# A change to a kernel

A Trainium2 kernel in raw Bass. Each change is traced through the code before it is run; then its result is given, and at the end why.

## The inputs

The reference program's inputs, by name, type and shape:

~~~text
x: float32 [1250, 1024]
src: int32 [40000]
dst: int32 [40000]
L0_gnn_rms_w: float32 [1024]
L0_gnn_W_down: float32 [1024, 256]
L0_gnn_Wl: float32 [256, 256]
L0_gnn_Wr: float32 [256, 256]
L0_gnn_att: float32 [4, 64]
L0_gnn_W_up: float32 [256, 1024]
L0_mix_Wq: float32 [1024, 1024]
L0_mix_bq: float32 [1024]
L0_mix_Wk: float32 [1024, 1024]
L0_mix_bk: float32 [1024]
L0_mix_Wv: float32 [1024, 1024]
L0_mix_bv: float32 [1024]
L0_mix_Wo: float32 [1024, 1024]
L0_mix_bo: float32 [1024]
L0_ffn_gate_w: float32 [512, 1024]
L0_ffn_up_w: float32 [512, 1024]
L0_ffn_down_w: float32 [1024, 512]
L0_ffn_s_in: float32 [1]
L0_ffn_s_in_down: float32 [1]
~~~

## The kernel

This version passes the check below. Parts that the changes do not touch are left out, as marked.

~~~python
import math
from contextlib import ExitStack
import concourse.bass as bass
from concourse import mybir
ALU = mybir.AluOpType
ACT = mybir.ActivationFunctionType
AX = mybir.AxisListType
F32 = mybir.dt.float32
BF16 = mybir.dt.bfloat16
I32 = mybir.dt.int32
U8 = mybir.dt.uint8
P = 128
N = 1250
E = 40000
D = 1024
HID = 256
H = 4
DH = HID // H
MR = DH + 1
HR = DH + 2
SLOPE = 0.2
ROW = H * HR
I = 512
C = 10
NC = N // C
KB = D // P
R = 6
RPC = 9
SLOTS = R * RPC
LAST = C * RPC - 1
PAD = 64
DG_HI, DG_LO = 40, 32
TC = E // NC
PIECES = 4
TP = TC // PIECES
NEG = -1.0e30
LN_EPS = 1e-5
RMS_EPS = 1e-6
FP4_MAX, FP8_MAX = 6.0, 448.0
QB = 16
SCALE = (D // 16) ** -0.5
EXPONENT = 0x7F800000
TIE_UP = 1.0 + 2.0 ** -22
HALF = 512
NH2 = N // 5
GRAM_AT, GROUP_US = 115.0, {"gram": 9.0, "p0": 4.0, "base": 7.7}
FIRST_ROUND_US, ROUND_US = 206.0, 8.6
GRAM = ([(m, 1) for m in range(4)] + [(m, 0) for m in range(4)] + [(m, 1) for m in range(4, 8)]
        + [(m, 0) for m in range(4, 8)])
def product_groups():
    g = []
    for n in range(5):
        g += [("hid", 2 * n, "act"), ("hid", 2 * n + 1, "act")]
    g += [("lr", c, "act") for c in range(C)] + [("lin", 0, "act")]
    for kind, eng in (("gram", "act"), ("p", "dve"), ("kv", "dve"), ("t1", "act"), ("t2", "act")):
        if kind == "p":
            g.append(("p0", 0, "dve"))
        g += [(kind, i, eng) for i in range(16)]
    g += [("bias", 0, "dve"), ("bias", 1, "dve")] + [("base", i, "act") for i in range(2 * C)]
    return g
def gps_layer(nc, x, src, dst, rms_w, w_down, wl, wr, att, w_up, wq, bq, wk_t, bk, wv_t, bv,
# ... lines 62 to 69 left out
    with ExitStack() as ctx:
        def sb(name, shape, dt=F32):
            return ctx.enter_context(nc.sbuf_tensor(name, shape, dt))
        def ps(name, shape, dt=F32):
            return ctx.enter_context(nc.psum_tensor(name, shape, dt))
        def sem(name):
            return ctx.enter_context(nc.semaphore(name))
        msg_table = nc.dram_tensor("msg_table", (N, ROW), F32, kind="Internal").ap()
        src_table = nc.dram_tensor("src_table", (1, E + PAD), I32, kind="Internal").ap()
        csr_dram = nc.dram_tensor("csr_dram", (2, DG_HI * DG_LO), F32, kind="Internal").ap()
        gu_dram = nc.dram_tensor("gu_dram", (P, KB, D), BF16, kind="Internal").ap()
        dn_dram = nc.dram_tensor("dn_dram", (P, 4, D), BF16, kind="Internal").ap()
# ... lines 82 to 94 left out
        round_mem = sb("round_mem", [P, 4 * (R + 1) * ROW + SLOTS * H + R * HID])
        xg = [round_mem[0:NC, i * (R + 1) * ROW:(i + 1) * (R + 1) * ROW].rearrange("p (j f) -> p j f", j=R + 1)
              for i in range(4)]
        m0 = 4 * (R + 1) * ROW
# ... lines 99 to 102 left out
        prod_mem = round_mem[:, 7872:]
        acc_sb = sb("acc_sb", [NC, C, ROW])
        z = sb("z", [NC, 3, R + 1, H])
        pz = sb("pz", [NC, 2, R + 1, H])
        idx = sb("idx", [NC, C, SLOTS], I32)
        unused = sb("unused", [NC, C, SLOTS], U8)
# ... lines 109 to 117 left out
        stats = sb("stats", [NC, 2, 6])
        rstd = sb("rstd", [NC, C])
        rrms = sb("rrms", [NC, C])
        small = sb("small", [NC, C])
        less_mean = sb("less_mean", [NC, C])
        minus_half = sb("minus_half", [NC, C])
        colsum = sb("colsum", [P, KB])
        p0_sb = sb("p0_sb", [P, KB])
# ... lines 126 to 153 left out
        tail_x_in = [sem("tail_x_in0"), sem("tail_x_in1")]
        wt_out = [sem("wt_out0"), sem("wt_out1")]
        stored = sem("stored")
        neigh_in = sem("neigh_in")
        xg_in = [sem(f"xg_in{i}") for i in range(4)]
        pool_const = sem("pool_const")
        pool_step = sem("pool_step")
        dve_step = sem("dve_step")
        act_step = sem("act_step")
        stats_done = sem("stats_done")
        rstd_done = sem("rstd_done")
        xhat_done = sem("xhat_done")
        wd_scaled, watt_done = sem("wd_scaled"), sem("watt_done")
        xt_tp, xt_taken = sem("xt_tp"), sem("xt_taken")
        digits_done, hist_read = sem("digits_done"), sem("hist_read")
        tot_done, off_done, csr_done = sem("tot_done"), sem("off_done"), sem("csr_done")
        flag_in, flag_all = sem("flag_in"), sem("flag_all")
        order_done, over_done = sem("order_done"), sem("over_done")
        sort_const, sort_count, sort_sum, sort_row, sort_part, sort_place, sort_src, sort_pick, sort_put, sorted_src = (
            sem(f"sort_{k}") for k in ("const", "count", "sum", "row", "part", "place", "src", "pick", "put", "done"))
        sort_dve, over_tick = sem("sort_dve"), sem("over_tick")
        over_edge, over_near, over_idx, over_xg, over_z, over_e, over_dve = (
            sem(f"over_{k}") for k in ("edge", "near", "idx", "xg", "z", "e", "dve"))
        start_done, idx_done = sem("start_done"), sem("idx_done")
        acc_full = sem("acc_full")
        acc_taken = {"act": sem("acc_taken_act"), "dve": sem("acc_taken_dve")}
        w_quantized = sem("w_quantized")
        wmax_done, gmax_done = sem("wmax_done"), sem("gmax_done")
        w_scaled, w_spread, w_rounded = sem("w_scaled"), sem("w_spread"), sem("w_rounded")
        q_scaled, q_spread, q_rounded = sem("q_scaled"), sem("q_spread"), sem("q_rounded")
        h_scaled, h_spread, h_rounded = sem("h_scaled"), sem("h_spread"), sem("h_rounded")
        wq_done, wq_tp, wq_taken = sem("wq_done"), sem("wq_tp"), sem("wq_taken")
        colsum_done = sem("colsum_done")
        lin_done = sem("lin_done")
        z_done, e_done, mul_done, sum_done = sem("z_done"), sem("e_done"), sem("mul_done"), sem("sum_done")
        acc_zeroed = sem("acc_zeroed")
        gnn_norm = sem("gnn_norm")
        gt_tp, gt_taken = sem("gt_tp"), sem("gt_taken")
        base_done = sem("base_done")
        ln2_done = sem("ln2_done")
        x2_full, x2_done = sem("x2_full"), sem("x2_done")
        stats2_done, rstd2_done = sem("stats2_done"), sem("rstd2_done")
        q_done, q_tp, q_taken = sem("q_done"), sem("q_tp"), sem("q_taken")
        gu_full, silu_done, hid_done = sem("gu_full"), sem("silu_done"), sem("hid_done")
        h_done, h_tp, h_taken = sem("h_done"), sem("h_tp"), sem("h_taken")
        down_full, y_done = sem("down_full"), sem("y_done")
        base = xhat
        ones_row = wslot[0][0:1, 2560:2560 + P]
        bias_row = wslot[0][0:1, 2560 + P:2560 + P + D]
        wup_sb = big_a[:, 0:2 * D].rearrange("p (k d) -> p k d", k=2)
        x_tile = [big_a[0:NC, (2 + i) * D:(3 + i) * D] for i in range(2)]
        ln2 = [big_a[0:NC, (4 + i) * D:(5 + i) * D] for i in range(2)]
        qa = big_a[0:NC, 6 * D:7 * D]
        silu = [big_a[0:NC, 7 * D + i * I:7 * D + (i + 1) * I] for i in range(2)]
        tail_mem = xhat_t[:, :, :].rearrange("p k n -> p (k n)")
        hidden = tail_mem[0:NC, 0:I]
        q_bf = [tail_mem[0:NC, (1 + i) * I:(2 + i) * I].bitcast(BF16) for i in range(2)]
        q_t = [tail_mem[:, (3 + i) * I:(4 + i) * I].bitcast(BF16).rearrange("p (k n) -> p k n", k=KB) for i in range(2)]
        h_bf = [tail_mem[0:NC, 5 * I + i * 256:5 * I + (i + 1) * 256].bitcast(BF16) for i in range(2)]
        h_t = [tail_mem[:, 6 * I + i * 256:6 * I + (i + 1) * 256].bitcast(BF16).rearrange("p (k n) -> p k n", k=4)
               for i in range(2)]
        gnn_tr = tail_mem[:, 7 * I:7 * I + 2 * N].rearrange("p (k n) -> p k n", k=2)
        tail_qs = tail_mem[0:NC, 7 * I + 2 * N:7 * I + 2 * N + 9 * 64].rearrange("p (a b) -> p a b", a=9)
        q_factors = [(tail_qs[:, 2 * i], tail_qs[:, 2 * i + 1]) for i in range(2)]
        h_factors = [(tail_qs[:, 4, 32 * i:32 * (i + 1)], tail_qs[:, 5, 32 * i:32 * (i + 1)]) for i in range(2)]
        gnn_out = [xr_sb[:, c, 0:HID] for c in range(C)]
        wgu_sb = wslot[1][:, :].bitcast(BF16).rearrange("p (k d) -> p k d", k=KB)
# ... lines 221 to 250 left out
        before = m_mem[0:NC, 1600:1600 + NC]
# ... lines 252 to 278 left out
        def view(n, d=HALF):
            return wslot[n % 2][:, :].rearrange("p (k d) -> p k d", d=d)
        block = ctx.enter_context(nc.Block())
        def turned_after(i):
            return [4 + i] if i < 4 else [3 + i] if 5 <= i <= 8 else []
        @block.sync
        def _(sp):
# ... lines 286 to 293 left out
            sp.dma_start(wlr_sb[:, :, HID:2 * HID], wr.rearrange("(k p) d -> p k d", p=P)).then_inc(gnn_w_in, 16)
            with nc.allow_non_contiguous_dma(reason="columns of small vectors"):
                for v, to in ((rms_w, rms_col), (bv, bv_col), (bq, bq_col)):
                    sp.dma_start(to[:], v.rearrange("(k p) -> p k", p=P)).then_inc(consts_in, 16)
            sp.dma_start(att_sb[:, :, 0:DH], att.unsqueeze(0).to_broadcast([P, H, DH])).then_inc(consts_in, 16)
            sp.dma_start(s_in_bc[:, 0:1], s_in.rearrange("(a b) -> a b", a=1).to_broadcast([P, 1])).then_inc(consts_in, 16)
            sp.dma_start(s_in_bc[:, 1:2], s_in_down.rearrange("(a b) -> a b", a=1).to_broadcast([P, 1])).then_inc(consts_in, 16)
            sp.dma_start(view(0, D), uses[0][1]).then_inc(w_in[0], 16)
            sp.wait_ge(hist_read, PIECES)
            sp.dma_start(view(1, D), uses[1][1]).then_inc(w_in[1], 16)
            for q in range(12):
# ... lines 305 to 312 left out
                if q == 4:
                    sp.wait_ge(acc_taken["act"], taken[index_of["lin", 0]])
                    sp.dma_start(msg_table.rearrange("(c p) f -> p c f", p=NC), acc_sb[:]).then_inc(table_out, 16)
                    sp.wait_ge(w_quantized, 1)
                    sp.dma_start(view(2), uses[2][1]).then_inc(w_in[0], 16)
# ... lines 318 to 330 left out
            sp.wait_ge(acc_full, index_of["gram", 15] + 1)
            sp.dma_start(bv_bc, bv.rearrange("(a d) -> a d", a=1).to_broadcast([P, D])).then_inc(vb_in, 16)
            sp.dma_start(bk_bc, bk.rearrange("(a d) -> a d", a=1).to_broadcast([P, D])).then_inc(vb_in, 16)
            for n in range(5, 11):
                sp.wait_ge(acc_full, read_by[n - 2])
# ... lines 336 to 353 left out
        def _(pool):
            steps = [0]
            def step(ins):
                steps[0] += 1
                ins.then_inc(pool_step, 1)
                pool.wait_ge(pool_step, steps[0])
            def by_block(to, factor, n):
                nb = n // QB
                v = to.rearrange("p (b i) -> p b i", i=QB)
                return nc.gpsimd.tensor_tensor(v, v, factor.unsqueeze(2).to_broadcast([to.shape[0], nb, QB]), ALU.mult)
            def enter_piece(q):
                pool.wait_ge(w_scaled, q + 1)
                by_block(wslot[(q // 4) % 2][:, (q % 4) * D:(q % 4 + 1) * D], w_factors[q % 2][1], D).then_inc(w_spread, 1)
            def leave_piece(q):
                pool.wait_ge(w_rounded, q + 1)
                by_block(wq_bf[q % 2], w_factors[q % 2][0], D).then_inc(wq_done, 1)
            def largest_weight(n):
                pool.wait_ge(wmax_done, n + 1)
                nc.gpsimd.partition_all_reduce(gmax[:, n:n + 1], wmax[:], P, bass.bass_isa.ReduceOp.max).then_inc(gmax_done, 1)
# ... lines 373 to 380 left out
            nc.gpsimd.iota(node_i, pattern=[[NC, C]], base=0, channel_multiplier=1).then_inc(pool_const, 1)
            nc.gpsimd.memset(minus_half[:], -0.5).then_inc(pool_const, 1)
            nc.gpsimd.memset(ones32, 1.0).then_inc(pool_const, 1)
            nc.gpsimd.memset(acc_sb[:], 1.0).then_inc(pool_const, 1)
            nc.gpsimd.memset(tick[:], 1.0).then_inc(over_tick, 1)
            pool.wait_ge(over_tick, 1)
# ... lines 387 to 390 left out
            pool.wait_ge(stats_done, 1)
            nc.gpsimd.tensor_tensor(rstd[:], small[:], minus_half[:], ALU.pow).then_inc(rstd_done, 1)
            pool.wait_ge(consts_in, 96)
            pool.wait_ge(gnn_w_in, 48)
            nc.gpsimd.tensor_tensor(wd_sb, wd_sb, rms_col[:].unsqueeze(2).to_broadcast([P, KB, HID]),
                                    ALU.mult).then_inc(wd_scaled, 1)
            pool.wait_ge(stats_done, 2)
            nc.gpsimd.tensor_tensor(rrms[:], small[:], minus_half[:], ALU.pow).then_inc(rstd_done, 1)
            pool.wait_ge(flag_in, 1)
            nc.gpsimd.partition_all_reduce(flags_all[:, 0:1], flags[:, 0:1], P, bass.bass_isa.ReduceOp.max).then_inc(flag_all, 1)
# ... lines 401 to 411 left out
            with pool.If(unordered > 0):
# ... lines 413 to 419 left out
                pool.wait_ge(sort_count, 2)
                pool.dma_start(is_node, csr_dram[0, 0:N].unsqueeze(0).to_broadcast([NC, N])).then_inc(sort_row, 16)
                pool.wait_ge(sort_place, 1)
                pool.wait_ge(sort_src, 16)
# ... lines 424 to 442 left out
            pool.wait_ge(table_out, 16)
            rounds_over = pool.value_load(flags_i[0:1, 1:2], min_val=0, max_val=E)
            with pool.If(rounds_over > 0):
                pool.wait_ge(wq_tp, 12)
                with pool.Fori(0, rounds_over) as r:
                    for c in range(C):
                        pool.wait_ge(over_tick, r * (2 * C) + (2 * c + 1))
                        pool.wait_ge(over_edge, r * C + (c + 1))
                        nc.gpsimd.tensor_tensor(tick[:, 1:2], tick[:, 1:2], tick[:, 1:2], ALU.mult).then_inc(over_tick, 1)
                        pool.indirect_dma_start(near_i, None, src_table, bass.IndirectOffsetOnAxis(edge_i, 1)).then_inc(over_near, 16)
                        pool.wait_ge(over_tick, r * (2 * C) + (2 * c + 2))
                        pool.wait_ge(over_idx, r * C + (c + 1))
                        nc.gpsimd.tensor_tensor(tick[:, 1:2], tick[:, 1:2], tick[:, 1:2], ALU.mult).then_inc(over_tick, 1)
                        for j in range(R):
                            pool.indirect_dma_start(xg[0][:, j, :], None, msg_table,
                                                    bass.IndirectOffsetOnAxis(idx_over[:, j:j + 1], 0)).then_inc(over_xg, 16)
                pool.wait_ge(over_done, 1)
            def add_x(c):
                if c < C:
                    if c == 0:
                        pool.wait_ge(acc_taken["act"], count["act"])
                    pool.wait_ge(tail_x_in[c % 2], 16 * (c // 2 + 1))
                    nc.gpsimd.tensor_tensor(base[:, c, :], base[:, c, :], x_tile[c % 2], ALU.add).then_inc(base_done, 1)
            def complete(g):
                c, r = divmod(g, RPC)
                if r == 0:
                    if g >= 1:
                        pool.wait_ge(lin_done, g)
                    step(nc.gpsimd.tensor_scalar(beside, unused[:, c, :].unsqueeze(2).to_broadcast([NC, SLOTS, H]), NEG, None, ALU.mult))
                    step(nc.gpsimd.tensor_tensor(beside, beside, xr_sb[:, c, DH:H * MR:MR].unsqueeze(1).to_broadcast([NC, SLOTS, H]), ALU.add))
                pool.wait_ge(xg_in[g % 4], 16 * R * (g // 4 + 1))
                lin = xg[g % 4][:, 0:R, DH:ROW:HR]
                nc.gpsimd.tensor_tensor(lin, lin, beside[:, r * R:(r + 1) * R, :], ALU.add).then_inc(lin_done, 1)
            for g in range(C * RPC):
                c, r = divmod(g, RPC)
                if g == LAST - 1:
                    add_x(0)
                if g == 1:
                    pool.wait_ge(wq_tp, 12)
                if g >= 4:
                    pool.wait_ge(sum_done, g - 3)
                for j in range(R):
                    pool.indirect_dma_start(xg[g % 4][:, j, :], None, msg_table,
                                            bass.IndirectOffsetOnAxis(idx[:, c, r * R + j:r * R + j + 1], 0)).then_inc(xg_in[g % 4], 16)
                if g >= 1:
                    complete(g - 1)
            complete(LAST)
            add_x(1)
            for k in range(-1, C + 1):
                c = k + 1
                if c < C:
                    pool.wait_ge(stats2_done, c + 1)
                    step(nc.gpsimd.tensor_tensor(rstd[:, c:c + 1], small[:, c:c + 1], minus_half[:, 0:1], ALU.pow))
                    nc.gpsimd.tensor_tensor(less_mean[:, c:c + 1], less_mean[:, c:c + 1], rstd[:, c:c + 1],
                                            ALU.mult).then_inc(rstd2_done, 1)
                if 0 <= k - 1 < C:
                    pool.wait_ge(h_scaled, k)
                    by_block(hidden, h_factors[(k - 1) % 2][1], I).then_inc(h_spread, 1)
                if c < C:
                    pool.wait_ge(q_scaled, c + 1)
                    by_block(ln2[c % 2], q_factors[c % 2][1], D).then_inc(q_spread, 1)
                if 0 <= k - 1 < C:
                    pool.wait_ge(h_rounded, k)
                    by_block(h_bf[(k - 1) % 2], h_factors[(k - 1) % 2][0], I).then_inc(h_done, 1)
                add_x(k + 3)
                if c < C:
                    pool.wait_ge(q_rounded, c + 1)
                    by_block(q_bf[c % 2], q_factors[c % 2][0], D).then_inc(q_done, 1)
        @block.tensor
        def _(pe):
            done = [0]
            def group(kind, i, products):
                n = index_of[kind, i]
                assert n == done[0]
                done[0] += 1
                if n >= 4:
                    pe.wait_ge(acc_taken[groups[n - 4][2]], taken[n - 4])
                for o, a, b, first, last in products:
                    if first is None:
                        mm = nc.tensor.transpose(o(acc[:, n % 4, :]), a, b)
                    else:
                        mm = nc.tensor.matmul(o(acc[:, n % 4, :]), a, b, start=first, stop=last)
                mm.then_inc(acc_full, 1)
            def count_receivers(q):
                pe.wait_ge(digits_done, q + 1)
                hi, lo = one_hot[q % 2]
                for t in range(TP):
                    mm = nc.tensor.matmul(hist_ps, hi[:, t, :], lo[:, t, :],
                                          start=(q == 0 and t == 0), stop=(q == PIECES - 1 and t == TP - 1))
                mm.then_inc(hist_read, 1)
            pe.wait_ge(pool_const, 1)
# ... lines 534 to 555 left out
            def turn_weights(first, last):
                for q in range(first, last):
                    pe.wait_ge(wq_done, q + 1)
                    if q >= 2:
                        pe.wait_ge(wq_taken, q - 1)
                    for k in range(KB):
                        mm = nc.tensor.transpose(tpb[:, q % 2, k * P:(k + 1) * P], wq_bf[q % 2][:, k * P:(k + 1) * P], identb[:])
                    mm.then_inc(wq_tp, 1)
# ... lines 564 to 588 left out
            for i in range(16):
                m, h = GRAM[i]
                if i < 12:
                    group("gram", i, [(lambda a: a, xhat[:, c, m * P:(m + 1) * P], xhat[:, c, h * HALF:(h + 1) * HALF],
                                       c == 0, c == C - 1) for c in range(C)])
                else:
                    if i == 12:
                        pe.wait_ge(acc_taken["act"], taken[index_of["gram", 3]])
# ... lines 597 to 638 left out
            def turn_attention(c):
                if c >= 2:
                    pe.wait_ge(gt_taken, c - 1)
                pe.wait_ge(gnn_norm, c + 1)
                for k in range(2):
                    mm = nc.tensor.transpose(tp[:, c % 2, k * NC:(k + 1) * NC], gnn_out[c][:, k * P:(k + 1) * P], ident[0:NC, 0:NC])
                mm.then_inc(gt_tp, 1)
# ... lines 646 to 648 left out
            def up(c):
                if c >= 1:
                    pe.wait_ge(x2_done, c)
                else:
                    pe.wait_ge(acc_taken["act"], count["act"])
                pe.wait_ge(gt_taken, c + 1)
                for h in range(2):
                    for k in range(2):
                        mm = nc.tensor.matmul(acc[0:NC, h, :], gnn_tr[:, k, c * NC:(c + 1) * NC],
                                              wup_sb[:, k, h * HALF:(h + 1) * HALF], start=(k == 0), stop=(k == 1))
                mm.then_inc(x2_full, 1)
            def turn_q(c):
                pe.wait_ge(q_done, c + 1)
                if c >= 1:
                    pe.wait_ge(q_taken, c)
                for k in range(KB):
                    mm = nc.tensor.transpose(tpb[:, 0, k * P:k * P + NC], q_bf[c % 2][:, k * P:(k + 1) * P], identb[0:NC, 0:NC])
                mm.then_inc(q_tp, 1)
            def gate_up(c):
                pe.wait_ge(q_taken, c + 1)
                if c >= 1:
                    pe.wait_ge(hid_done, c)
                for h in range(2):
                    for k in range(KB):
                        mm = nc.tensor.matmul(acc[0:NC, 2 + h, :], q_t[c % 2][:, k, 0:NC], wgu_sb[:, k, h * HALF:(h + 1) * HALF],
                                              start=(k == 0), stop=(k == KB - 1))
                mm.then_inc(gu_full, 1)
# ... lines 676 to 705 left out
        for n in range(index_of["gram", 0], len(groups)):
            kind, i, _ = groups[n]
            at = max(at, freed.get(n - 4, 0))
            if i == 0 and kind in ("p", "kv", "t1", "t2", "base"):
                at = max(at, freed[n - 1])
            at += GROUP_US.get(kind, 6.9) if kind != "gram" or i < 12 else 2.0
            if kind == "gram" and i < 9:
                freed[n] = at + 1.5
                continue
            round_of[n] = max(0, math.ceil((at - FIRST_ROUND_US) / ROUND_US))
            freed[n] = max(at, FIRST_ROUND_US + round_of[n] * ROUND_US) + 1.5
        def due(engine, g):
            return [n for n in round_of if groups[n][2] == engine
                    and (round_of[n] == g if g is not None else round_of[n] >= C * RPC)]
        def gt_round(c):
            return max((c + 1) * RPC + 2, 1 + max(g for g in range(C * RPC + 1) if due("act", g if g < C * RPC else None)))
        @block.scalar
        def _(act):
            def normalize(c):
                act.wait_ge(rstd2_done, c + 1)
                if c >= 2:
                    act.wait_ge(q_done, c - 1)
                nc.scalar.activation(ln2[c % 2], base[:, c, :], ACT.Identity, scale=rstd[:, c:c + 1],
                                     bias=less_mean[:, c:c + 1]).then_inc(ln2_done, 1)
            def take_attention(c):
                act.wait_ge(gt_tp, c + 1)
                nc.scalar.copy(gnn_tr[:, :, c * NC:(c + 1) * NC],
                               tp[:, c % 2, 0:2 * NC].rearrange("p (k n) -> p k n", k=2)).then_inc(gt_taken, 1)
            def piece(q):
                act.wait_ge(wq_tp, q + 1)
                if q >= 2:
                    act.wait_ge(wt_out[q % 2], 16 * (q // 2))
                if q < 8:
                    nc.scalar.copy(wt_stage[q % 2], tpb[:, q % 2, :]).then_inc(wq_taken, 1)
                else:
                    nc.scalar.copy(wt_stage[q % 2].rearrange("p (i j o) -> p j i o", i=4, j=2),
                                   tpb[:, q % 2, :].rearrange("p (j i o) -> p j i o", i=4, j=2)).then_inc(wq_taken, 1)
            def take(n):
# ... lines 744 to 751 left out
                elif kind == "lr":
                    if i == 0:
                        act.wait_ge(rstd_done, 2)
                        act.wait_ge(pool_const, 7)
                    nc.scalar.activation(acc_sb[:, i, :].rearrange("p (h d) -> p h d", d=HR)[:, :, 0:DH],
                                         a[0:NC, 0:HID].rearrange("p (h d) -> p h d", d=DH), ACT.Copy, scale=rrms[:, i:i + 1])
                    nc.scalar.activation(xr_sb[:, i, :].rearrange("p (h d) -> p h d", d=MR)[:, :, 0:DH],
                                         a[0:NC, HID:2 * HID].rearrange("p (h d) -> p h d", d=DH), ACT.Copy,
                                         scale=rrms[:, i:i + 1]).then_inc(t, 1)
                elif kind == "lin":
                    for c in range(C):
                        b = 2 * H * c
                        nc.scalar.activation(acc_sb[:, c, DH:ROW:HR], a[0:NC, b:b + H], ACT.Copy, scale=rrms[:, c:c + 1])
                        ins = nc.scalar.activation(xr_sb[:, c, DH:H * MR:MR], a[0:NC, b + H:b + 2 * H], ACT.Copy,
                                                   scale=rrms[:, c:c + 1])
                    ins.then_inc(t, 1)
                elif kind == "gram":
                    m, h = GRAM[i]
# ... lines 770 to 772 left out
                elif kind == "t2":
                    mb, nb = divmod(m, 2)
                    if i == 15:
                        nc.scalar.activation(ones_row, ident[0:1, :], ACT.Identity, scale=0.0, bias=1.0)
                    nc.scalar.activation(mat_a[:, 4 * h + mb, nb * HALF:(nb + 1) * HALF], a, ACT.Copy, scale=SCALE).then_inc(t, 1)
                elif kind == "base":
                    c, h = divmod(i, 2)
# ... lines 780 to 789 left out
                    take(index_of["hid", c])
            piece(0)
            for c in range(C):
                take(index_of["lr", c])
            take(index_of["lin", 0])
            for q in range(1, 4):
                piece(q)
            for i in range(9):
                take(index_of["gram", i])
                for q in turned_after(i):
                    piece(q)
            handled = {index_of["gram", i] for i in range(9)}
            act.wait_ge(order_done, 2)
            rounds_over = act.value_load(flags_i[0:1, 1:2], min_val=0, max_val=E)
            with act.If(rounds_over > 0):
                with act.Fori(0, rounds_over) as r:
                    for c in range(C):
                        act.wait_ge(over_z, r * C + (c + 1))
                        nc.scalar.activation(pz[:, 0], z[:, 0], ACT.Exp).then_inc(over_e, 1)
                act.wait_ge(over_done, 1)
            for g in range(C * RPC):
                c, r = divmod(g, RPC)
                for n in due("act", g):
                    if n not in handled:
                        take(n)
                for i in range(C - 1):
                    if gt_round(i) == g:
                        take_attention(i)
                if g == LAST - 1:
                    normalize(0)
                act.wait_ge(z_done, g + 1)
                nc.scalar.activation(pz[:, g % 2], z[:, g % 3], ACT.Exp).then_inc(e_done, 1)
                act.wait_ge(e_done, g + 1)
                for j in range(R + 1):
                    if j == R and g >= 1:
                        act.wait_ge(sum_done, g)
                    for h in range(H):
                        cols = slice(h * HR, (h + 1) * HR)
                        of = xg[g % 4][:, j, cols] if j < R else acc_sb[:, c, cols]
                        ins = nc.scalar.activation(xg[g % 4][:, j, cols], of, ACT.Copy, scale=pz[:, g % 2, j, h:h + 1])
                ins.then_inc(mul_done, 1)
            assert not due("act", None) and gt_round(C - 2) < LAST - 2
            for k in range(-1, C + 1):
                if k == 0:
                    take_attention(C - 1)
                if 1 <= k + 1 < C:
                    normalize(k + 1)
                c = k
                if 0 <= c < C:
                    act.wait_ge(gu_full, c + 1)
                    if c >= 2:
                        act.wait_ge(hid_done, c - 1)
                    nc.scalar.activation(silu[c % 2], acc[0:NC, 2, :], ACT.Silu, scale=cscale[0:NC, 0:1]).then_inc(silu_done, 1)
                c = k - 1
                if 0 <= c < C:
                    act.wait_ge(h_tp, c + 1)
                    if c >= 2:
                        act.wait_ge(down_full, c - 1)
                    nc.scalar.copy(h_t[c % 2][:, :, 0:NC], tpb[:, 1, 0:4 * P].rearrange("p (k n) -> p k n", k=4)[:, :, 0:NC]).then_inc(h_taken, 1)
                c = k + 1
                if 0 <= c < C:
                    act.wait_ge(q_tp, c + 1)
                    if c >= 2:
                        act.wait_ge(gu_full, c - 1)
                    nc.scalar.copy(q_t[c % 2][:, :, 0:NC], tpb[:, 0, :].rearrange("p (k n) -> p k n", k=KB)[:, :, 0:NC]).then_inc(q_taken, 1)
        @block.vector
        def _(dve):
            steps = [0]
            def step(ins):
                steps[0] += 1
                ins.then_inc(dve_step, 1)
                dve.wait_ge(dve_step, steps[0])
            def scales(amax, g, p, nb, factors):
                sc8, inv = factors
                e, magic = (t[:, 0:nb] for t in ((qs[:, 0], qs[:, 1]) if p == P else (tail_qs[:, 6], tail_qs[:, 7])))
                step(nc.vector.tensor_scalar(sc8, amax, 1.0 / FP4_MAX, g, ALU.mult, ALU.mult))
                step(nc.vector.tensor_scalar(sc8, sc8, FP8_MAX, 0.0, ALU.min, ALU.max))
                step(nc.vector.tensor_scalar(e.bitcast(I32), sc8.bitcast(I32), EXPONENT, None, ALU.bitwise_and))
                step(nc.vector.tensor_scalar(magic, e, 2.0 ** -6, 1.5 * 2.0 ** 20, ALU.max, ALU.mult))
                step(nc.vector.tensor_tensor(sc8, sc8, magic, ALU.add))
                step(nc.vector.tensor_tensor(sc8, sc8, magic, ALU.subtract))
                step(nc.vector.tensor_scalar(e, sc8, 2.0 ** -9, None, ALU.max))
                step(nc.vector.reciprocal(magic, e))
                return nc.vector.tensor_scalar(inv, magic, g, TIE_UP, ALU.mult, ALU.mult)
            def round_to_fp4(v, to, t):
                step(nc.vector.tensor_scalar(t.bitcast(I32), v.bitcast(I32), EXPONENT, None, ALU.bitwise_and))
                step(nc.vector.tensor_scalar(t, t, 1.0, 4.0, ALU.max, ALU.min))
                step(nc.vector.scalar_tensor_tensor(v, t, 1.5 * 2.0 ** 22, v, ALU.mult, ALU.add))
                step(nc.vector.scalar_tensor_tensor(to, t, -1.5 * 2.0 ** 22, v, ALU.mult, ALU.add))
                return nc.vector.tensor_scalar(to, to, FP4_MAX, -FP4_MAX, ALU.min, ALU.max)
            def block_max(to, v):
                return nc.vector.tensor_reduce(to, v.rearrange("p (b i) -> p b i", i=QB), AX.X, ALU.max,
                                               apply_absolute_value=True)
            for c in range(C):
# ... lines 884 to 886 left out
                step(nc.vector.bn_aggr(mean_var[:, c, :], stats[:].rearrange("p a b -> p (a b)")))
            nc.vector.tensor_scalar(small[:], mean_var[:, :, 1], LN_EPS, None, ALU.add).then_inc(stats_done, 1)
            dve.wait_ge(rstd_done, 1)
            for c in range(C):
                nc.vector.tensor_scalar(xhat[:, c, :], xhat[:, c, :], mean_var[:, c, 0:1], rstd[:, c:c + 1],
                                        ALU.subtract, ALU.mult).then_inc(xhat_done, 1)
            step(nc.vector.tensor_tensor(small[:], rstd[:], rstd[:], ALU.mult))
            step(nc.vector.tensor_tensor(small[:], small[:], mean_var[:, :, 1], ALU.mult))
            nc.vector.tensor_scalar(small[:], small[:], RMS_EPS, None, ALU.add).then_inc(stats_done, 1)
            dve.wait_ge(pool_const, 7)
            dve.wait_ge(edges_in, 48)
# ... lines 898 to 910 left out
            def one_hots(q):
                if q >= 2:
                    dve.wait_ge(hist_read, q - 1)
                for i, w in enumerate((DG_HI, DG_LO)):
                    ins = nc.vector.tensor_tensor(one_hot[q % 2][i],
                                                  digit_f[:, i, q * TP:(q + 1) * TP].unsqueeze(2).to_broadcast([NC, TP, w]),
                                                  iota_b[:, 0:w].unsqueeze(1).to_broadcast([NC, TP, w]), ALU.is_equal)
                ins.then_inc(digits_done, 1)
            for q in range(2):
                one_hots(q)
            def weight_max(n):
                dve.wait_ge(w_in[n % 2], 16 * (n // 2 + 1))
                if n >= 1:
                    dve.wait_ge(gmax_done, n)
                step(block_max(blk_max, wslot[n % 2][:, :]))
                nc.vector.tensor_reduce(wmax[:], blk_max, AX.X, ALU.max).then_inc(wmax_done, 1)
            def weight_scale(n):
                dve.wait_ge(gmax_done, n + 1)
                step(nc.vector.reciprocal(cscale[:, n:n + 1], gmax[:, n:n + 1]))
                step(nc.vector.tensor_scalar(gs[:, n:n + 1], cscale[:, n:n + 1], FP8_MAX * FP4_MAX, None, ALU.mult))
            def piece_scales(q):
                n, i = divmod(q, 4)
                if q >= 2:
                    dve.wait_ge(wq_done, q - 1)
                scales(blk_max[:, i * 64:(i + 1) * 64], gs[:, n:n + 1], P, 64, w_factors[q % 2]).then_inc(w_scaled, 1)
            def piece_rounded(q):
                dve.wait_ge(w_spread, q + 1)
                if q >= 2:
                    dve.wait_ge(wq_tp, q - 1)
                round_to_fp4(wslot[(q // 4) % 2][:, (q % 4) * D:(q % 4 + 1) * D], wq_bf[q % 2], wt).then_inc(w_rounded, 1)
            def weight_end(n):
                dve.wait_ge(w_rounded, 4 * n + 4)
                s = s_in_bc[:, 0:1] if n < 2 else s_in_bc[:, 1:2]
                step(nc.vector.tensor_scalar(cscale[:, n:n + 1], gs[:, n:n + 1], s, None, ALU.mult))
                nc.vector.reciprocal(cscale[:, n:n + 1], cscale[:, n:n + 1]).then_inc(w_quantized, 1)
# ... lines 946 to 1023 left out
            for n in (1, 2):
# ... lines 1025 to 1027 left out
                for q in range(4 * n, 4 * n + 4):
                    if q < 4 * n + 3:
                        piece_scales(q + 1)
                    if q == 10:
                        dve.wait_ge(neigh_in, 16 * C)
                        node_b = node_f[:].unsqueeze(2).to_broadcast([NC, C, SLOTS])
                        deg_b = deg_f[:].unsqueeze(2).to_broadcast([NC, C, SLOTS])
                        slot_b = iota_f[:, 0:SLOTS].unsqueeze(1).to_broadcast([NC, C, SLOTS])
                        step(nc.vector.tensor_tensor(t_idx, neigh, node_b, ALU.subtract))
                        step(nc.vector.tensor_tensor(lt_idx, slot_b, deg_b, ALU.is_lt))
# ... lines 1038 to 1042 left out
            for k in range(KB):
                ins = nc.vector.tensor_reduce(colsum[:, k:k + 1], xhat_t[:, k, :], AX.X, ALU.add)
            ins.then_inc(colsum_done, 1)
            def take(n):
                kind, i, _ = groups[n]
                dve.wait_ge(acc_full, n + 1)
                a = acc[:, n % 4, :]
                t = acc_taken["dve"]
                h, m = divmod(i, 8)
                cols = slice(h * HALF, (h + 1) * HALF)
                if kind == "p0":
                    nc.vector.scalar_tensor_tensor(p0_sb[:], bv_col[:], float(N), a[:, 0:KB], ALU.mult, ALU.add).then_inc(t, 1)
                elif kind == "p":
                    dve.wait_ge(vb_in, 32)
                    nc.vector.scalar_tensor_tensor(mat_b[:, m, cols], bv_bc[:, cols], colsum[:, m:m + 1], a,
                                                   ALU.mult, ALU.add).then_inc(t, 1)
                elif kind == "kv":
                    nc.vector.scalar_tensor_tensor(mat_a[:, m, cols], bk_bc[:, cols], p0_sb[:, m:m + 1], a,
                                                   ALU.mult, ALU.add).then_inc(t, 1)
                elif kind == "bias":
                    dve.wait_ge(bo_in, 16)
                    cols = slice(i * HALF, (i + 1) * HALF)
                    nc.vector.scalar_tensor_tensor(bias_row[:, cols], a[0:1, :], SCALE, bias_row[:, cols],
                                                   ALU.mult, ALU.add).then_inc(t, 1)
            m4 = msum.rearrange("p (j h d) -> p j h d", j=R, d=DH)
            m_flat = msum.rearrange("p (j f) -> p j f", j=R)
            att_b = att_sb[0:NC].rearrange("p h d -> p (h d)").unsqueeze(1).to_broadcast([NC, R, HID])
            def add_receiver(g):
                dve.wait_ge(xg_in[g % 4], 16 * R * (g // 4 + 1))
                c = g // RPC
                return nc.vector.tensor_tensor(m4, xg[g % 4][:, 0:R, :].rearrange("p j (h d) -> p j h d", d=HR)[:, :, :, 0:DH],
                                               xr_sb[:, c, :].rearrange("p (h d) -> p h d", d=MR)[:, :, 0:DH].unsqueeze(1)
                                               .to_broadcast([NC, R, H, DH]), ALU.add)
            def close(g):
                c, r = divmod(g, RPC)
                dve.wait_ge(mul_done, g + 1)
                nc.vector.tensor_reduce(acc_sb[:, c, :], xg[g % 4].rearrange("p j f -> p f j"), AX.X, ALU.add).then_inc(sum_done, 1)
                if r == RPC - 1:
                    dve.wait_ge(sum_done, g + 1)
                    heads = acc_sb[:, c, :].rearrange("p (h d) -> p h d", d=HR)
                    den = stats[:, 0, 0:H]
                    step(nc.vector.tensor_scalar(den, heads[:, :, MR], 1e-16, None, ALU.add))
                    step(nc.vector.reciprocal(den, den))
                    nc.vector.tensor_tensor(gnn_out[c].rearrange("p (h d) -> p h d", d=DH), heads[:, :, 0:DH],
                                            den.unsqueeze(2).to_broadcast([NC, H, DH]), ALU.mult).then_inc(gnn_norm, 1)
            for w in wt_out:
                dve.wait_ge(w, 16 * 6)
            rounds_over = dve.value_load(flags_i[0:1, 1:2], min_val=0, max_val=E)
            with dve.If(rounds_over > 0):
                seq = [0]
                def link(ins, r):
                    seq[0] += 1
                    ins.then_inc(over_dve, 1)
                    dve.wait_ge(over_dve, seq[0] if r is None else r * LINKS + (3 + seq[0]))
                LINKS = 18 * C
                nc.vector.tensor_scalar(next_edge, start_f[:], float(SLOTS), None, ALU.add).then_inc(over_dve, 1)
                nc.vector.tensor_scalar(left, deg_f[:], float(-SLOTS), None, ALU.add).then_inc(over_dve, 1)
                nc.vector.tensor_copy(slot_f, iota_f[:, 0:R]).then_inc(over_dve, 1)
                dve.wait_ge(over_dve, 3)
                with dve.Fori(0, rounds_over) as r:
                    for c in range(C):
                        node = node_f[:, c:c + 1]
                        nc.vector.tensor_scalar(edge_i, next_edge[:, c:c + 1], float(E), None, ALU.min).then_inc(over_edge, 1)
                        link(nc.vector.tensor_scalar(mine, slot_f, left[:, c:c + 1], None, ALU.is_lt), r)
                        link(nc.vector.tensor_scalar(none_f, slot_f, left[:, c:c + 1], NEG, ALU.is_gt, ALU.mult), r)
                        dve.wait_ge(over_near, r * (16 * C) + 16 * (c + 1))
                        link(nc.vector.tensor_scalar(near_f, near_i, node, None, ALU.subtract), r)
                        link(nc.vector.tensor_tensor(near_f, near_f, mine, ALU.mult), r)
                        nc.vector.tensor_scalar(idx_over, near_f, node, None, ALU.add).then_inc(over_idx, 1)
                        dve.wait_ge(over_xg, r * (16 * R * C) + 16 * R * (c + 1))
                        link(nc.vector.tensor_tensor(m4, xg[0][:, 0:R, :].rearrange("p j (h d) -> p j h d", d=HR)[:, :, :, 0:DH],
                                                     xr_sb[:, c, :].rearrange("p (h d) -> p h d", d=MR)[:, :, 0:DH].unsqueeze(1).to_broadcast([NC, R, H, DH]),
                                                     ALU.add), r)
                        link(nc.vector.scalar_tensor_tensor(m_flat, m_flat, 0.0, att_b, ALU.max, ALU.mult), r)
                        link(nc.vector.tensor_reduce(z[:, 0, 0:R, :], m4, AX.X, ALU.add), r)
                        link(nc.vector.tensor_tensor(z[:, 0, 0:R, :], z[:, 0, 0:R, :], xg[0][:, 0:R, DH:ROW:HR], ALU.add), r)
                        link(nc.vector.tensor_tensor(z[:, 0, 0:R, :], z[:, 0, 0:R, :], xr_sb[:, c, DH:H * MR:MR].unsqueeze(1).to_broadcast([NC, R, H]), ALU.add), r)
                        link(nc.vector.tensor_tensor(z[:, 0, 0:R, :], z[:, 0, 0:R, :], none_f.unsqueeze(2).to_broadcast([NC, R, H]), ALU.add), r)
                        link(nc.vector.tensor_copy(z[:, 0, R, :], top_first[:, c, :]), r)
                        link(nc.vector.tensor_reduce(top_first[:, c, :], z[:, 0].rearrange("p j h -> p h j"), AX.X, ALU.max), r)
                        link(nc.vector.tensor_tensor(z[:, 0], z[:, 0], top_first[:, c, :].unsqueeze(1).to_broadcast([NC, R + 1, H]), ALU.subtract), r)
                        dve.nop().then_inc(over_z, 1)
                        dve.wait_ge(over_e, r * C + (c + 1))
                        for j in range(R + 1):
                            of = xg[0][:, j, :] if j < R else acc_sb[:, c, :]
                            ins = nc.vector.tensor_tensor(xg[0][:, j, :].rearrange("p (h d) -> p h d", d=HR), of.rearrange("p (h d) -> p h d", d=HR),
                                                          pz[:, 0, j, :].unsqueeze(2).to_broadcast([NC, H, HR]), ALU.mult)
                            if j >= R - 1:
                                link(ins, r)
                        link(nc.vector.tensor_reduce(acc_sb[:, c, :], xg[0].rearrange("p j f -> p f j"), AX.X, ALU.add), r)
                        link(nc.vector.tensor_scalar(next_edge[:, c:c + 1], next_edge[:, c:c + 1], float(R), None, ALU.add), r)
                        link(nc.vector.tensor_scalar(left[:, c:c + 1], left[:, c:c + 1], float(-R), None, ALU.add), r)
                    assert seq[0] == LINKS, seq
                dve.nop().then_inc(over_done, 1)
            def residual(c):
                dve.wait_ge(x2_full, c + 1)
                dve.wait_ge(base_done, c + 1)
                nc.vector.tensor_tensor(base[:, c, :].rearrange("p (a b) -> p a b", a=2), acc[0:NC, 0:2, :],
                                        base[:, c, :].rearrange("p (a b) -> p a b", a=2), ALU.add).then_inc(x2_done, 1)
                dve.wait_ge(x2_done, c + 1)
                nc.vector.bn_stats(stats[:, 0, :], base[:, c, 0:HALF])
                step(nc.vector.bn_stats(stats[:, 1, :], base[:, c, HALF:D]))
                step(nc.vector.bn_aggr(mean_var[:, c, :], stats[:].rearrange("p a b -> p (a b)")))
                nc.vector.tensor_scalar(less_mean[:, c:c + 1], mean_var[:, c, 0:1], -1.0, None, ALU.mult)
                nc.vector.tensor_scalar(small[:, c:c + 1], mean_var[:, c, 1:2], LN_EPS, None, ALU.add).then_inc(stats2_done, 1)
            small_max = tail_qs[:, 8]
            def row_scales(c):
                dve.wait_ge(ln2_done, c + 1)
                step(block_max(small_max, ln2[c % 2]))
                if c >= 2:
                    dve.wait_ge(q_done, c - 1)
                scales(small_max, s_in_bc[0:NC, 0:1], NC, 64, q_factors[c % 2]).then_inc(q_scaled, 1)
            def rows_rounded(c):
                dve.wait_ge(q_spread, c + 1)
                if c >= 2:
                    dve.wait_ge(q_tp, c - 1)
                round_to_fp4(ln2[c % 2], q_bf[c % 2], qa).then_inc(q_rounded, 1)
            def hidden_scales(c):
                dve.wait_ge(silu_done, c + 1)
                nc.vector.scalar_tensor_tensor(hidden, acc[0:NC, 3, :], cscale[0:NC, 1:2], silu[c % 2], ALU.mult, ALU.mult).then_inc(hid_done, 1)
                dve.wait_ge(hid_done, c + 1)
                step(block_max(small_max[:, 0:32], hidden))
                if c >= 2:
                    dve.wait_ge(h_done, c - 1)
                scales(small_max[:, 0:32], s_in_bc[0:NC, 1:2], NC, 32, h_factors[c % 2]).then_inc(h_scaled, 1)
            def hidden_rounded(c):
                dve.wait_ge(h_spread, c + 1)
                if c >= 2:
                    dve.wait_ge(h_tp, c - 1)
                round_to_fp4(hidden, h_bf[c % 2], qa[:, 0:I]).then_inc(h_rounded, 1)
            def finish(c):
                dve.wait_ge(down_full, c + 1)
                nc.vector.scalar_tensor_tensor(base[:, c, :].rearrange("p (a b) -> p a b", a=2), tp[0:NC, 0:2, :],
                                               cscale[0:NC, 2:3], base[:, c, :].rearrange("p (a b) -> p a b", a=2),
                                               ALU.mult, ALU.add).then_inc(y_done, 1)
            step(add_receiver(0))
            for g in range(C * RPC):
                c, r = divmod(g, RPC)
                for n in due("dve", g):
                    take(n)
                if g == LAST - 2:
                    residual(0)
                if g == LAST:
                    row_scales(0)
                zz, top = z[:, g % 3], z[:, (g + 1) % 3, R, :]
                if g >= 2:
                    dve.wait_ge(e_done, g - 1)
                if r == 0:
                    step(nc.vector.tensor_copy(zz[:, R, :], top_first[:, c, :]))
                step(nc.vector.scalar_tensor_tensor(m_flat, m_flat, 0.0, att_b, ALU.max, ALU.mult))
                step(nc.vector.tensor_reduce(zz[:, 0:R, :], m4, AX.X, ALU.add))
                dve.wait_ge(lin_done, g + 1)
                step(nc.vector.tensor_tensor(zz[:, 0:R, :], zz[:, 0:R, :], xg[g % 4][:, 0:R, DH:ROW:HR], ALU.add))
                step(nc.vector.tensor_reduce(top, zz.rearrange("p j h -> p h j"), AX.X, ALU.max))
                nc.vector.tensor_tensor(zz, zz, top.unsqueeze(1).to_broadcast([NC, R + 1, H]), ALU.subtract).then_inc(z_done, 1)
                dve.wait_ge(z_done, g + 1)
                if g + 1 < C * RPC:
# ... lines 1200 to 1219 left out
def kernel(x, src, dst, L0_gnn_rms_w, L0_gnn_W_down, L0_gnn_Wl, L0_gnn_Wr, L0_gnn_att, L0_gnn_W_up, L0_mix_Wq,
# ... lines 1221 to 1232 left out
    for name, a in given.items():
        a = np.ascontiguousarray(a)
        arrays[f"in_{name}"] = a
        args[name] = nc.dram_tensor(f"in_{name}", a.shape, mybir.dt.from_np(a.dtype), kind="ExternalInput").ap()
    args["out"] = nc.dram_tensor("out_x", (N, D), F32, kind="ExternalOutput").ap()
# ... lines 1238 to 1241 left out
~~~

## The check

Each version is built for the chip and then run in the instruction-level simulator with its race detector on. The run must end, and the outputs must be finite and agree with the reference within bounds. A version can fail by a data race, a semaphore race, a deadlock, NaN or inf, wrong values, a read of memory that it has not written, or a refusal by the build. The simulator fills memory that was never written with NaN and refuses most reads of bytes that still belong to an earlier tile.

## Change 1, to the kernel above

~~~diff
--- before.py
+++ after.py
@@ -184,7 +184,7 @@
         h_scaled, h_spread, h_rounded = sem("h_scaled"), sem("h_spread"), sem("h_rounded")
         wq_done, wq_tp, wq_taken = sem("wq_done"), sem("wq_tp"), sem("wq_taken")
         colsum_done = sem("colsum_done")
-        lin_done = sem("lin_done")
+        lin_done, rescaled = sem("lin_done"), sem("rescaled")
         z_done, e_done, mul_done, sum_done = sem("z_done"), sem("e_done"), sem("mul_done"), sem("sum_done")
         acc_zeroed = sem("acc_zeroed")
         gnn_norm = sem("gnn_norm")
@@ -473,20 +473,29 @@
                 pool.wait_ge(xg_in[g % 4], 16 * R * (g // 4 + 1))
                 lin = xg[g % 4][:, 0:R, DH:ROW:HR]
                 nc.gpsimd.tensor_tensor(lin, lin, beside[:, r * R:(r + 1) * R, :], ALU.add).then_inc(lin_done, 1)
+            def rescale(g):
+                if g >= 1:
+                    pool.wait_ge(sum_done, g)
+                pool.wait_ge(e_done, g + 1)
+                nc.gpsimd.tensor_tensor(xg[g % 4][:, R, :].rearrange("p (h d) -> p h d", d=HR),
+                                        acc_sb[:, g // RPC, :].rearrange("p (h d) -> p h d", d=HR),
+                                        pz[:, g % 2, R, :].unsqueeze(2).to_broadcast([NC, H, HR]), ALU.mult).then_inc(rescaled, 1)
             for g in range(C * RPC):
                 c, r = divmod(g, RPC)
                 if g == LAST - 1:
                     add_x(0)
                 if g == 1:
                     pool.wait_ge(wq_tp, 12)
-                if g >= 4:
-                    pool.wait_ge(sum_done, g - 3)
+                if g >= 3:
+                    rescale(g - 3)
                 for j in range(R):
                     pool.indirect_dma_start(xg[g % 4][:, j, :], None, msg_table,
                                             bass.IndirectOffsetOnAxis(idx[:, c, r * R + j:r * R + j + 1], 0)).then_inc(xg_in[g % 4], 16)
                 if g >= 1:
                     complete(g - 1)
             complete(LAST)
+            for g in range(LAST - 2, LAST + 1):
+                rescale(g)
             add_x(1)
             for k in range(-1, C + 1):
                 c = k + 1
@@ -820,13 +829,10 @@
                 act.wait_ge(z_done, g + 1)
                 nc.scalar.activation(pz[:, g % 2], z[:, g % 3], ACT.Exp).then_inc(e_done, 1)
                 act.wait_ge(e_done, g + 1)
-                for j in range(R + 1):
-                    if j == R and g >= 1:
-                        act.wait_ge(sum_done, g)
+                for j in range(R):
                     for h in range(H):
                         cols = slice(h * HR, (h + 1) * HR)
-                        of = xg[g % 4][:, j, cols] if j < R else acc_sb[:, c, cols]
-                        ins = nc.scalar.activation(xg[g % 4][:, j, cols], of, ACT.Copy, scale=pz[:, g % 2, j, h:h + 1])
+                        ins = nc.scalar.activation(xg[g % 4][:, j, cols], xg[g % 4][:, j, cols], ACT.Copy, scale=pz[:, g % 2, j, h:h + 1])
                 ins.then_inc(mul_done, 1)
             assert not due("act", None) and gt_round(C - 2) < LAST - 2
             for k in range(-1, C + 1):
@@ -1076,6 +1082,7 @@
             def close(g):
                 c, r = divmod(g, RPC)
                 dve.wait_ge(mul_done, g + 1)
+                dve.wait_ge(rescaled, g + 1)
                 nc.vector.tensor_reduce(acc_sb[:, c, :], xg[g % 4].rearrange("p j f -> p f j"), AX.X, ALU.add).then_inc(sum_done, 1)
                 if r == RPC - 1:
                     dve.wait_ge(sum_done, g + 1)
~~~

### Trace

1. Hunks in order, without judgement.
 - Semaphores: `rescaled` is created beside `lin_done`.
 - Pool, new `rescale(g)`: waits `sum_done >= g` (for g >= 1) and `e_done >= g + 1`, reads `acc_sb[:, g // RPC, :]` and `pz[:, g % 2, R, :]`, writes `xg[g % 4][:, R, :]`, increments `rescaled`.
 - Pool, round loop: the wait `sum_done >= g - 3` from g = 4 becomes `rescale(g - 3)` from g = 3.
 - Pool, after `complete(LAST)`: `rescale` for LAST - 2, LAST - 1 and LAST, ahead of `add_x(1)`.
 - Scalar engine: the multiply loop covers only j < R, and its wait `sum_done >= g` goes.
 - Vector engine: `close(g)` also waits `rescaled >= g + 1`.

2. Operand legality. `xg` row R is [100, 264], viewed as [100, 4, 66]. `acc_sb[:, c, :]` has the same view, and `pz[:, g % 2, R, :]` is [100, 4] broadcast to [100, 4, 66]. `xg` is a slice of `round_mem`, and all three operands come from `sb(...)`, so they are in SBUF as fp32. The Trainium skill forbids this engine PSUM. Nothing is illegal here, and no space is added.

3. First values read. Does Pool read `acc_sb` in round 0 after the scalar engine has filled it? The message store waits `acc_taken["act"]` up to `lin`, and Pool waits `table_out >= 16` before its rounds. The overflow branch rewrites `acc_sb`, and there Pool waits `over_done`. The 1.0 columns are Pool's own memset from long before, and the same store reads them. For g >= 1, `sum_done >= g` covers the write by `close(g - 1)`. The `pz` value is covered by `e_done >= g + 1`.

4. Does the gather still wait for its slot? At g = 4, `rescale(1)` waits `sum_done >= 1`, so `close(0)` has read slot 0. At g = 50, `rescale(47)` waits `sum_done >= 47`, the old value g - 3. At g = 3 the slot is fresh. Row R of the slot is also protected by `sum_done >= g`, stronger than the g - 3 it needs. This reuse stays ordered.

5. `pz` has two halves, and the reader of its row R is now another engine. Can the Exp of round g + 2 overwrite the half that `rescale(g)` reads? That Exp waits `z_done >= g + 3`. If the vector engine runs `close(g)` before the z of round g + 2, its wait on `rescaled >= g + 1` orders the two. The call to `close` inside the loop is in lines left out (1200 to 1219), so its place cannot be fixed; the question remains open and bears no weight here.

6. Middle of the loop, Pool at g = 50. `rescale(47)` needs `e_done >= 48`. Exp 47 needs `z_done >= 48`, which needs `lin_done >= 48`, that is `complete(47)`, issued in Pool's trip 48. It also needs `sum_done >= 47`, hence `close(46)`, hence `rescaled >= 47`, from trip 49. Everything required of Pool lies in earlier trips, so a lag of three rounds does not block by itself.

7. The end of the loop. `LAST = C * RPC - 1` = 89. Pool's trip 88 (`g == LAST - 1`) runs `add_x(0)`, then `rescale(85)`; trip 89 runs `rescale(86)`, its gathers and `complete(88)`. Next come `complete(89)`, `rescale(87)`, `rescale(88)`, `rescale(89)`, `add_x(1)` and only then the loop over k. Its first trip, k = -1 with c = 0, waits `stats2_done >= 1`, computes `rstd[:, 0:1]` and `less_mean[:, 0:1]`, and increments `rstd2_done` for the first time.

8. Could `add_x(0)` in trip 88 block `rescale(85)`? It waits `acc_taken["act"] >= count["act"]`. The assertion `gt_round(C - 2) < LAST - 2` puts the last scalar take at round 85 or earlier, before Exp 85. By then Pool has issued `rescale(84)`, which lets `close(84)` finish. From the printed lines this does not block.

9. What does `rescale(88)` need? `pool.wait_ge(e_done, g + 1)` is `e_done >= 89`, which is the Exp of scalar round 88. Scalar round 88 starts with:
 `if g == LAST - 1: normalize(0)`
 and `normalize(0)` opens with `act.wait_ge(rstd2_done, c + 1)`, so `rstd2_done >= 1`. The Exp for round 88 and its `e_done` increment stand after that in the scalar engine's program. At that point `e_done` is 88 at most from rounds 0 to 87.

10. Does anything else raise `rstd2_done`? The only printed increment is Pool's in the loop over k. Pool reaches it after `rescale(88)`. The cycle is therefore:
 - Pool in `rescale(88)` waits for `e_done` = 89.
 - The scalar engine, in `normalize(0)` of round 88, waits for `rstd2_done` = 1.
 - `rstd2_done` is raised by Pool after `rescale(88)`.
 Each engine runs its own instruction stream in program order, and a wait stops those behind it, so neither moves.

11. Was the old order free of this? After `complete(LAST)` Pool ran `add_x(1)` and the k = -1 trip. `complete(89)` needs gathers that wait only `sum_done >= 86` and Pool's own `lin_done`. None of it up to the `rstd2_done` increment needs Exp 88, so `rstd2_done` could rise while the scalar engine sat in `normalize(0)`. The new tail rescales create the dependence.

12. Other engines cannot release it. The vector engine's `residual(0)` at g = 87 supplies `stats2_done`, but Pool is not there yet to consume it. At g = 89, `row_scales(0)` waits `ln2_done >= 1`, which comes from the same blocked `normalize(0)`. The cycle depends on neither data nor timing.

13. Weighing. The operands, slot reuse and middle rounds hold up. The `pz` overwrite hinges on unseen lines and would at most be a possible race. The cycle between `rescale(LAST - 1)` on Pool and `normalize(0)` on the scalar engine is met on every schedule, shortly before the rounds end. The forecast is a hang, with Pool stopped at `e_done >= 89` and the scalar engine at `rstd2_done >= 1`.

Verdict before the run: it deadlocks (chance of passing: 3 in 100).

### Result

The version deadlocked.

~~~text
DeadlockException: Deadlock detected!
simulate(): machine quiescent with 46 timeline(s) still parked — deadlock:
  core 0 I-11522: parked on SemWait { wait: SyncWait { sync_type: semaphore, id: 203, ant_name: Some("ln2_done"), wait_mode: sem_ge_imm, wait_value: Some(1), wait_reg: None }, receive_overhead_ns: 7 }
  core 0 I-143: parked on SemWait { wait: SyncWait { sync_type: semaphore, id: 202, ant_name: Some("base_done"), wait_mode: sem_ge_imm, wait_value: Some(2), wait_reg: None }, receive_overhead_ns: 0 }
  core 0 I-2830: parked on SemWait { wait: SyncWait { sync_type: semaphore, id: 195, ant_name: Some("e_done"), wait_mode: sem_ge_imm, wait_value: Some(89), wait_reg: None }, receive_overhead_ns: 35 }
[cut]
~~~

## Trying a fix

Steps 9 and 10 found this cycle: `e_done` at 89 is Pool's wait in `rescale(88)`, and `ln2_done` at 1 is the vector engine's in `row_scales(0)`. The message is cut before any `rstd2_done` line. Pool must raise `rstd2_done` before `rescale(LAST - 1)`.

~~~diff
--- before.py
+++ after.py
@@ -495,14 +495,18 @@
                     complete(g - 1)
             complete(LAST)
-            for g in range(LAST - 2, LAST + 1):
-                rescale(g)
+            def row_norm(c):
+                pool.wait_ge(stats2_done, c + 1)
+                step(nc.gpsimd.tensor_tensor(rstd[:, c:c + 1], small[:, c:c + 1], minus_half[:, 0:1], ALU.pow))
+                nc.gpsimd.tensor_tensor(less_mean[:, c:c + 1], less_mean[:, c:c + 1], rstd[:, c:c + 1],
+                                        ALU.mult).then_inc(rstd2_done, 1)
+            rescale(LAST - 2)
+            row_norm(0)
+            rescale(LAST - 1)
+            rescale(LAST)
             add_x(1)
             for k in range(-1, C + 1):
                 c = k + 1
-                if c < C:
-                    pool.wait_ge(stats2_done, c + 1)
-                    step(nc.gpsimd.tensor_tensor(rstd[:, c:c + 1], small[:, c:c + 1], minus_half[:, 0:1], ALU.pow))
-                    nc.gpsimd.tensor_tensor(less_mean[:, c:c + 1], less_mean[:, c:c + 1], rstd[:, c:c + 1],
-                                            ALU.mult).then_inc(rstd2_done, 1)
+                if 1 <= c < C:
+                    row_norm(c)
                 if 0 <= k - 1 < C:
                     pool.wait_ge(h_scaled, k)
~~~

`rescale(87)` needs Exp 87, which precedes `normalize(0)`. `row_norm(0)` then needs only `residual(0)` of round 87, and its increment frees `normalize(0)`, Exp 88 and `row_scales(0)`. Both remaining rescales can follow, and `rstd2_done` still rises once per c. The left-out vector lines remain a risk: a wait on `base_done` or `q_spread` before `close(88)` would block `rescale(89)`, and a late `close` would expose `pz`. Both seem unlikely, so a pass is expected. Chance of passing: 87 in 100.

The patched version passed the check.

The run confirms the order `rescale(87)`, `row_norm(0)`, `rescale(88)`, and that the change is kept whole; the patched version was not run on a chip. The patch cures the fault, and `row_norm(0)` ahead of `rescale(88)` adds no needless order, since Exp 88 already depends on `rstd2_done`. The forecast guessed at left-out vector lines, and the pass shows that they block neither remaining rescale. Its remark that a late `close` would expose `pz` is false: other printed waits order the overwrite, as the hindsight on step 5 shows.

## Why change 1 failed

A wait holds back every later increment in its engine's stream, so a signal that the awaited event itself needs must stand ahead of the wait. The rule comes from the code, with the Trainium skill's overview that every engine has its own instruction stream and meets others only through semaphores. Before the change, Pool had no Exp wait between `complete(LAST)` and the k = -1 trip. A chip would hang as well, likely ending in `NRT_TIMEOUT`; not run.

The trace in hindsight. The forecast was right, for the true cause. Steps 7, 9 and 10 decided it, and their numbers recount.

Step 11 is false in one detail: "Pool's own `lin_done`" is not waited on by `complete(89)`, because 89 = 9 * 9 + 8 gives r = 8 and the wait stands under `if r == 0`. Its conclusion holds.

Step 2 has the partition count wrong: `NC = N // C` is 1250 // 10 = 125, so the shapes are [125, 264], [125, 4, 66] and [125, 4]. Its finding that the operands are legal does not depend on that count.

Steps 5 and 13 are wrong that the `pz` overwrite hinges on the left-out place of `close`. For g up to 86, the z of round g + 2 waits `lin_done >= g + 3`, raised by `complete(g + 2)`, which Pool issues in trip g + 3 behind `rescale(g)`. Each Pool core finishes its share of `rescale(g)` before its share of `complete(g + 2)`, so Exp g + 2 comes after the read. For g = 87, Exp 89 stands behind `normalize(0)`, whose `rstd2_done` Pool raises after `rescale(87)`, in change 1 as in the patched version. Rounds 88 and 89 have no Exp g + 2.

To carry over. When work that waits on another engine is added to an engine's stream, check whether that other engine must first receive, directly or through a third engine, a semaphore raised later in the same stream, above all where the next phase is started early, as `normalize(0)` is in round `LAST - 1`.
